# Macaron block: MoE, phase attention, expert attention and selective state scan

A Trainium2 kernel in Tile, and a series of changes to it. Each change is traced through the code, then its result is given.

The kernel keeps each batch's residual stream `xs[b]` in SBUF and adds the result of every sub-layer to it: `moe`, `phase_attention`, `moe`, expert attention, a state scan, and expert attention again. Each sub-layer is one or three Python generators, and `weave` traces the generators' steps interleaved by the times given in `parts`. TensorE computes the products, many of them as three float32r terms from high and low parts, after the setup in PSUM tags "mm", "tr" and "acc" with 4, 2 and 2 one-bank slots. ScalarE and VectorE evacuate the results and, with GpSimd, combine them, and the DMA queues load weights and broadcast scan rows. Dependencies follow the traced accesses of each tile, a tag's slots gate its tiles, and the `since`/`fence` edges order activations against table loads.

## The inputs

The reference program's inputs, by name, type and shape:

~~~text
L0_attn_x: float32 [8, 512, 128]
L0_attn_wavelengths: float32 [128]
L0_attn_phase_bias: float32 [128]
L0_attn_Wq: float32 [128, 128]
L0_attn_bq: float32 [128]
L0_attn_Wk: float32 [128, 128]
L0_attn_bk: float32 [128]
L0_attn_Wv: float32 [128, 128]
L0_attn_bv: float32 [128]
L0_attn_Wo: float32 [128, 128]
L0_attn_bo: float32 [128]
L0_ffn_gate_w: float32 [8, 128]
L0_ffn_expert_w: float32 [8, 128, 128]
L1_attn_W_in: float32 [128, 512]
L1_attn_K_conv: float32 [4, 1, 256]
L1_attn_b_conv: float32 [256]
L1_attn_W_x: float32 [128, 96]
L1_attn_W_dt: float32 [64, 256]
L1_attn_b_dt: float32 [256]
L1_attn_A_log: float32 [256, 16]
L1_attn_D: float32 [256]
L1_attn_W_out: float32 [256, 128]
L1_attn_b_out: float32 [128]
L1_ffn_sim_matrix: float32 [128, 16]
L1_ffn_gates: float32 [16]
L1_ffn_q_proj: float32 [16, 128, 64]
L1_ffn_k_proj: float32 [16, 128, 64]
L1_ffn_v_proj: float32 [16, 128, 64]
L1_ffn_o_proj: float32 [16, 64, 128]
~~~

## The kernel

This version passes the check below.

~~~python
import math
from contextlib import ExitStack
import concourse.bass as bass
import concourse.tile as tile
from concourse import mybir
from concourse._compat import with_exitstack
from concourse.masks import make_identity
F32 = mybir.dt.float32
FR = mybir.dt.float32r
BF = mybir.dt.bfloat16
I32 = mybir.dt.int32
AF = mybir.ActivationFunctionType
ALU = mybir.AluOpType
AX = mybir.AxisListType
P = 128
EPS = 1e-5
EXP_LN = "natural_log_exp_and_others"
ROUND = 12582912.0
TWO_PI = 2.0 * math.pi
HALF_DOWN = 0.49999997
MOE_ACT = (1, 3, 5, 7)
QKV_ACT = (1, 3, 5, 7)
PART_BUFS, HS_BUFS, DA_BUFS = 3, 3, 3
LN_BUFS = dict(xn=1, xnT=1, xp=2)
WAVE, PHASE, BQ, BK, BV, BCONV, DSKIP, ALOG, NCOLS = 0, 1, 2, 3, 4, 5, 7, 9, 41
BO, BOUT, GATES, WAVER, BDT, KCONV, NROWS = 0, 128, 256, 272, 400, 656, 1680
@with_exitstack
def macaron_kernel(
    ctx: ExitStack,
    tc: tile.TileContext,
    x_in: bass.AP,
    gate_w: bass.AP,
    expert_w: bass.AP,
    wqkvo: bass.AP,
    proj_w: bass.AP,
    o_w: bass.AP,
    sim_w: bass.AP,
    in_w: bass.AP,
    x_w: bass.AP,
    dt_w: bass.AP,
    out_w: bass.AP,
    cols_in: bass.AP,
    rows_in: bass.AP,
    out: bass.AP,
):
    nc = tc.nc
    B, S, C = x_in.shape
    J = S // P
    NE0 = gate_w.shape[1]
    NE1 = sim_w.shape[1]
    HD1 = 64
    W3 = 3 * HD1
    NH = 2
    NS = 16
    DTR = 64
    const = ctx.enter_context(tc.tile_pool(name="const", bufs=1))
    small = ctx.enter_context(tc.tile_pool(name="small", bufs=3))
    dram = ctx.enter_context(tc.tile_pool(name="dram", bufs=2, space=bass.MemoryType.DRAM))
    f32 = lambda ap: ap.bitcast(F32)
    since, fence = [], [None]
    def behind(i, name):
        tc.add_manual_dep(
            i.ins,
            name,
            mybir.DependencyInfo(mybir.DependencyClass.NoSync, mybir.DependencyReason.DATA),
            reason="table order",
        )
    def act(*args, **kwargs):
        i = nc.scalar.activation(*args, **kwargs)
        if fence[0] is not None:
            behind(i, fence[0])
        since.append(i.ins.name)
    def other_table(calls):
        for args, kwargs in calls:
            i = nc.scalar.activation(*args, **kwargs)
            for name in since:
                behind(i, name)
            since[:] = [i.ins.name]
        keep_exp_ln()
    def keep_exp_ln():
        i = nc.scalar.preload_act_table_set(EXP_LN)
        for name in since:
            behind(i, name)
        since[:] = []
        fence[0] = i.ins.name
    def weave(parts):
        steps = []
        for i, (start, end, n, gen) in enumerate(parts):
            steps += [(start + (end - start) * k / n, i, gen) for k in range(n)]
        for _, _, gen in sorted(steps, key=lambda v: v[:2]):
            next(gen)
        for _, _, _, gen in parts:
            for _ in gen:
                raise AssertionError("a step too many")
    xs = [const.tile([P, J, C], F32, tag=f"x{b}", name=f"x{b}") for b in range(B)]
    def load_x(b):
        nc.sync.dma_start(xs[b], x_in[b].rearrange("(j p) c -> p j c", p=P))
    def load(pool, name, src, tag=None):
        t = pool.tile(list(src.shape), F32, tag=tag or name, name=name)
        nc.sync.dma_start(t, src)
        return t
    load_x(0)
    gw = load(const, "gw", gate_w)
    keep_exp_ln()
    ident = const.tile([P, P], F32, tag="ident", name="ident")
    make_identity(nc, ident)
    ident_bf = const.tile([P, P], BF, tag="ident_bf", name="ident_bf")
    nc.vector.tensor_copy(ident_bf, ident)
    ones = const.tile([P, P], F32, tag="ones", name="ones")
    nc.gpsimd.memset(ones, 1.0)
    half_pi = const.tile([P, 1], F32, tag="half_pi", name="half_pi")
    nc.gpsimd.memset(half_pi, math.pi / 2)
    mask = const.tile([P, P], BF, tag="mask", name="mask")
    nc.gpsimd.memset(mask, 0.0)
    nc.gpsimd.affine_select(
        out=mask, in_=mask, compare_op=ALU.is_ge, fill=-1e30, base=0, pattern=[[-1, P]], channel_multiplier=1
    )
    rank_i = const.tile([P, J, NE1], I32, tag="rank_i", name="rank_i")
    nc.gpsimd.iota(rank_i, pattern=[[0, J], [-1, NE1]], base=NE1, channel_multiplier=0)
    rank = const.tile([P, J, NE1], F32, tag="rank", name="rank")
    nc.vector.tensor_copy(rank, rank_i)
    def split_into(hi, lo, src):
        nc.scalar.copy(hi, src)
        nc.vector.tensor_sub(lo, src, f32(hi))
    def parts_of(pool, shape, name):
        return [pool.tile(shape, FR, tag=f"{name}_{i}", name=f"{name}_{i}") for i in ("hi", "lo")]
    def split(pool, src, name):
        both = parts_of(pool, list(src.shape), name)
        split_into(*both, src)
        return both
    def product3(out, lhs, rhs, first=True, final=True):
        for k, (a, b) in enumerate(((0, 0), (0, 1), (1, 0))):
            nc.tensor.matmul(out, lhsT=lhs[a], rhs=rhs[b], start=first and k == 0, stop=final and k == 2)
    def rsqrt(v, name, up=0):
        y = small.tile([P, J], F32, tag="rs_y", name=f"y_{name}")
        a = small.tile([P, J], F32, tag="rs_a", name=f"a_{name}")
        act(a, v, AF.Ln, scale=float(2.0 ** (2 * up)))
        act(y, a, AF.Exp, scale=-0.5)
        if up:
            nc.vector.tensor_scalar_mul(y, y, float(2.0**up))
        n = small.tile([P, J], F32, tag="rs_n", name=f"n_{name}")
        nc.vector.tensor_mul(n, v, y)
        nc.vector.tensor_mul(n, n, y)
        nc.vector.tensor_scalar(n, n, -0.5, 1.5, ALU.mult, ALU.add)
        nc.vector.tensor_mul(y, y, n)
        return y
    def layernorm_t(lnp, b, name, pt, whole=False, dest=None):
        x = xs[b]
        st = small.tile([P, J, 6], F32, tag="ln_st", name=f"st_{name}")
        mv = small.tile([P, J, 2], F32, tag="ln_mv", name=f"mv_{name}")
        for j in range(J):
            nc.vector.bn_stats(st[:, j, :], x[:, j, :])
        for j in range(J):
            nc.vector.bn_aggr(mv[:, j, :], st[:, j, :])
        ve = small.tile([P, J], F32, tag="ln_ve", name=f"ve_{name}")
        nc.vector.tensor_scalar_add(ve, mv[:, :, 1], EPS)
        rstd = rsqrt(ve, f"ln_{name}")
        off = small.tile([P, J], F32, tag="ln_off", name=f"off_{name}")
        nc.vector.scalar_tensor_tensor(off, mv[:, :, 0], -1.0, rstd, ALU.mult, ALU.mult)
        xn = lnp.tile([P, J, C], F32, tag="xn", name=f"xn_{name}", bufs=LN_BUFS["xn"])
        for j in range(J):
            if name[:2] == "ss":
                nc.scalar.activation(
                    xn[:, j, :], x[:, j, :], AF.Identity, bias=off[:, j : j + 1], scale=rstd[:, j : j + 1]
                )
            else:
                nc.gpsimd.tensor_scalar(
                    xn[:, j, :], x[:, j, :], rstd[:, j : j + 1], off[:, j : j + 1], ALU.mult, ALU.add
                )
            nc.tensor.transpose(pt[:, j * P : (j + 1) * P], xn[:, j, :], ident)
        if dest is None:
            dest = [lnp.tile([P, S], FR, tag=f"x{i}", name=f"x{i}_{name}", bufs=LN_BUFS["xp"]) for i in "hl"]
        nc.scalar.copy(dest[0], pt)
        xnT = None
        if whole:
            xnT = lnp.tile([P, S], F32, tag="xnT", name=f"xnT_{name}", bufs=LN_BUFS["xnT"])
            nc.scalar.copy(xnT, pt)
            nc.gpsimd.tensor_sub(dest[1], xnT, f32(dest[0]))
        else:
            nc.vector.tensor_sub(dest[1], pt, f32(dest[0]))
        return dest, xnT, mv, rstd
    def tok(parts, j):
        return [t[:, j * P : (j + 1) * P] for t in parts]
    def bc(v, n):
        return v.unsqueeze(2).to_broadcast([P, J, n])
    def first_max(lg, n, name):
        m = small.tile([P, J], F32, tag=f"{name[:2]}m", name=f"m_{name}")
        nc.vector.tensor_reduce(m, lg, AX.X, ALU.max)
        oh = small.tile([P, J, n], F32, tag=f"{name[:2]}oh{n}", name=f"oh_{name}")
        nc.vector.tensor_tensor(oh, lg, bc(m, n), ALU.is_equal)
        rk = rank[:, :, NE1 - n :]
        nc.vector.tensor_mul(oh, oh, rk)
        r = small.tile([P, J], F32, tag="top_r", name=f"r_{name}")
        nc.vector.tensor_reduce(r, oh, AX.X, ALU.max)
        nc.vector.tensor_tensor(oh, rk, bc(r, n), ALU.is_equal)
        return m, oh
    def top2(lg, n, name):
        m1, oh1 = first_max(lg, n, f"t1{name}")
        rest = small.tile([P, J, n], F32, tag=f"rest{n}", name=f"rest_{name}")
        nc.vector.scalar_tensor_tensor(rest, oh1, -1e30, lg, ALU.mult, ALU.add)
        m2, oh2 = first_max(rest, n, f"t2{name}")
        return m1, oh1, m2, oh2
    MOE_STEPS = 3 + 2 * J
    def moe(pool, psum, b, name):
        x = xs[b]
        xp, xnT, _, _ = layernorm_t(pool, b, name, psum("tr", [P, S], f"ptx_{name}"), whole=True)
        yield
        pl = psum("tr", [P, J, NE0], f"pl_{name}")
        for j in range(J):
            nc.tensor.matmul(pl[:, j, :], lhsT=xnT[:, j * P : (j + 1) * P], rhs=gw, start=True, stop=True)
        lg = small.tile([P, J, NE0], F32, tag="lg0", name=f"lg_{name}")
        nc.scalar.copy(lg, pl)
        m1, oh1, m2, oh2 = top2(lg, NE0, name)
        e = small.tile([P, J], F32, tag="moe_e", name=f"e_{name}")
        nc.vector.tensor_sub(e, m2, m1)
        act(e, e, AF.Exp)
        r = small.tile([P, J], F32, tag="moe_r", name=f"r_{name}")
        nc.vector.tensor_scalar(r, e, 1.0, 2.0, ALU.add, ALU.mult)
        nc.vector.reciprocal(r, r)
        nc.vector.tensor_mul(e, e, r)
        nc.vector.tensor_mul(oh1, oh1, bc(r, NE0))
        nc.vector.tensor_mul(oh2, oh2, bc(e, NE0))
        w = small.tile([P, J, NE0], F32, tag="moe_w", name=f"w_{name}")
        nc.vector.tensor_add(w, oh1, oh2)
        yield
        sums = {}
        half = NE0 // 2
        for h in range(2):
            for j in range(J):
                pe = psum("mm", [P, half, C], f"pe_{name}_{j}_{h}")
                product3(
                    pe.rearrange("p e c -> p (e c)"), tok(xp, j), [t[:, h * 512 : (h + 1) * 512] for t in ew]
                )
                for i in range(half):
                    k = h * half + i
                    if k in MOE_ACT:
                        if k not in sums:
                            sums[k] = pool.tile(
                                [P, J, C], F32, tag="my" if sums else "my0", name=f"my_{name}_{k}", bufs=4 if sums else 2
                            )
                        nc.scalar.activation(sums[k][:, j, :], pe[:, i, :], AF.Copy, scale=w[:, j, k : k + 1])
                    else:
                        nc.vector.scalar_tensor_tensor(
                            x[:, j, :], pe[:, i, :], w[:, j, k : k + 1], x[:, j, :], ALU.mult, ALU.add
                        )
                yield
            for k in MOE_ACT[1:]:
                if k // half == h:
                    nc.gpsimd.tensor_add(sums[MOE_ACT[0]], sums[MOE_ACT[0]], sums[k])
        nc.gpsimd.tensor_add(x, x, sums[MOE_ACT[0]])
        yield
    PHASE_STEPS = 5 + 2 * J
    def phase_attention(pool, psum, b):
        xp, xnT, _, _ = layernorm_t(pool, b, f"pa{b}", psum("tr", [P, S], f"ptx_pa{b}"), whole=True)
        yield
        angles = []
        for i in range(2):
            pq = psum("mm", [P, S], f"pq_{b}_{i}")
            product3(pq, [t[:, i, :] for t in wqk], xp)
            turn = pool.tile([P, S], F32, tag="turn", name=f"turn_{b}_{i}")
            nc.scalar.activation(turn, pq, AF.Identity, bias=shift[:, i : i + 1])
            n = pool.tile([P, S], F32, tag="whole", name=f"n_{b}_{i}", bufs=1)
            nc.vector.tensor_scalar(n, turn, ROUND, ROUND, ALU.add, ALU.subtract)
            f = pool.tile([P, S], F32, tag="frac", name=f"f_{b}_{i}", bufs=3)
            nc.vector.tensor_sub(f, turn, n)
            nc.vector.tensor_scalar(f, f, HALF_DOWN, -HALF_DOWN, ALU.min, ALU.max)
            a = pool.tile([P, S], F32, tag="absf", name=f"a_{b}_{i}", bufs=3)
            nc.scalar.activation(a, f, AF.Abs)
            angles.append((f, a))
            yield
        po = psum("mm", [P, J, C], f"po_{b}")
        for j in range(J):
            nc.tensor.matmul(po[:, j, :], lhsT=xnT[:, j * P : (j + 1) * P], rhs=wvo, start=True, stop=True)
        vo = pool.tile([P, J, C + 1], F32, tag="vo", name=f"vo_{b}")
        nc.vector.tensor_add(vo[:, :, :C], po, bvo.unsqueeze(1).to_broadcast([P, J, C]))
        nc.gpsimd.memset(vo[:, :, C : C + 1], 1.0)
        yield
        hi = pool.tile([P, 4, S], FR, tag="trig_hi", name=f"trig_hi_{b}")
        lo = pool.tile([P, 4, S], FR, tag="trig_lo", name=f"trig_lo_{b}")
        sines = []
        for i, (f, a) in enumerate(angles):
            for k, (src, kw) in enumerate(((f, dict(scale=TWO_PI)), (a, dict(scale=-TWO_PI, bias=half_pi)))):
                sines.append(((src, src, AF.Sin), kw))
        other_table(sines)
        for i in range(2):
            for k in range(2):
                t = sines[2 * i + k][0][0]
                nc.vector.tensor_copy(hi[:, 2 * i + k, :], t)
                eng = nc.gpsimd if k else nc.vector
                eng.tensor_sub(lo[:, 2 * i + k, :], t, f32(hi[:, 2 * i + k, :]))
        yield
        eT = pool.tile([P, J, S], F32, tag="eT", name=f"eT_{b}")
        for j in range(J):
            pc = psum("mm", [P, S], f"pc_{b}_{j}")
            for i in range(2):
                product3(
                    pc,
                    [t[:, 2 + i, j * P : (j + 1) * P] for t in (hi, lo)],
                    [t[:, i, :] for t in (hi, lo)],
                    first=i == 0,
                    final=i == 1,
                )
            act(eT[:, j, :], pc, AF.Exp, scale=1.0 / math.sqrt(P))
            yield
        for q in range(J):
            pz = psum("acc", [P, C + 1], f"pz_{b}_{q}")
            for j in range(J):
                nc.tensor.matmul(
                    pz, lhsT=eT[:, j, q * P : (q + 1) * P], rhs=vo[:, j, :], start=j == 0, stop=j == J - 1
                )
            r = small.tile([P, 1], F32, tag="pa_r", name=f"par_{b}_{q}")
            nc.vector.reciprocal(r, pz[:, C : C + 1])
            nc.vector.scalar_tensor_tensor(xs[b][:, q, :], pz[:, :C], r, xs[b][:, q, :], ALU.mult, ALU.add)
            yield
    GATE_STEPS = 3
    QKV_STEPS = NE1 // 2 * 2 + 1
    ATT_STEPS = 1 + 2 * J + NE1 // 2 + 1
    def expert_gates(pool, psum, b, name, held):
        xp, xnT, mv, rstd = layernorm_t(pool, b, name, psum("tr", [P, S], f"ptx_{name}"), whole=True)
        ss = small.tile([P, J], F32, tag="ea_ss", name=f"ss_{name}")
        nc.vector.tensor_mul(ss, rstd, rstd)
        nc.vector.tensor_mul(ss, ss, mv[:, :, 1])
        nc.vector.tensor_scalar(ss, ss, float(C), 1e-24, ALU.mult, ALU.max)
        rn = rsqrt(ss, f"ea_{name}", up=20)
        yield
        pl = psum("tr", [P, J, NE1], f"pl_{name}")
        for j in range(J):
            nc.tensor.matmul(pl[:, j, :], lhsT=xnT[:, j * P : (j + 1) * P], rhs=simn, start=True, stop=True)
        lg = small.tile([P, J, NE1], F32, tag="lg1", name=f"lg_{name}")
        nc.vector.tensor_mul(lg, pl, bc(rn, NE1))
        nc.vector.tensor_sub(lg, lg, sg.unsqueeze(1).to_broadcast([P, J, NE1]))
        m1, oh1, _, oh2 = top2(lg, NE1, name)
        gm = small.tile([P, J], F32, tag="gm", name=f"gm_{name}")
        nc.vector.tensor_scalar_max(gm, m1, 0.0)
        off = small.tile([P, J], F32, tag="off", name=f"off_{name}")
        nc.vector.tensor_scalar(off, m1, 0.0, None, ALU.is_le)
        nc.vector.tensor_add(oh1, oh1, oh2)
        nc.vector.tensor_mul(oh1, oh1, bc(off, NE1))
        on = small.tile([P, J, NE1], F32, tag="on", name=f"on_{name}")
        nc.vector.scalar_tensor_tensor(on, lg, 0.0, oh1, ALU.is_gt, ALU.add)
        rw = small.tile([P, J, NE1], F32, tag="rw", name=f"rw_{name}")
        nc.vector.scalar_tensor_tensor(rw, lg, 0.0, bc(gm, NE1), ALU.max, ALU.subtract)
        act(rw, rw, AF.Exp)
        nc.vector.tensor_mul(rw, rw, on)
        rs = small.tile([P, J], F32, tag="rs", name=f"rs_{name}")
        nc.vector.tensor_reduce(rs, rw, AX.X, ALU.add)
        nc.vector.reciprocal(rs, rs)
        nc.vector.tensor_mul(rw, rw, bc(rs, NE1))
        yield
        rw2 = pool.tile([P, J, P], F32, tag="rw2", name=f"rw2_{name}", bufs=1)
        nc.gpsimd.memset(rw2, 0.0)
        nc.vector.tensor_copy(rw2[:, :, :NE1].bitcast(FR), rw)
        nc.vector.tensor_sub(rw2[:, :, NE1 : 2 * NE1], rw, rw2[:, :, :NE1])
        prw = psum("tr", [P, S], f"prw_{name}")
        for j in range(J):
            nc.tensor.transpose(prw[:, j * P : (j + 1) * P], rw2[:, j, :], ident)
        rwT = pool.tile([P, S], FR, tag="rwT", name=f"rwT_{name}")
        nc.scalar.copy(rwT, prw)
        held[name] = xp, rw, rwT
        yield
    def expert_qkv(pool, psum, b, name, held):
        xp, rw, rwT = held[name]
        qkv = pool.tile([P, J, W3], F32, tag="qkv", name=f"qkv_{name}")
        sums = None
        for h in range(NE1 // 2):
            parts = None
            for j in range(J):
                pp = psum("mm", [P, 2, W3], f"pp_{name}_{j}_{h}")
                product3(
                    pp.rearrange("p e w -> p (e w)"),
                    tok(xp, j),
                    [t[:, h * 2 * W3 : (h + 1) * 2 * W3] for t in pw],
                )
                if h in QKV_ACT:
                    if parts is None:
                        parts = [
                            pool.tile([P, J, W3], F32, tag="part", name=f"part_{name}_{h}_{i}", bufs=PART_BUFS)
                            for i in range(2)
                        ]
                    for i in range(2):
                        k = 2 * h + i
                        nc.scalar.activation(parts[i][:, j, :], pp[:, i, :], AF.Copy, scale=rw[:, j, k : k + 1])
                else:
                    for i in range(2):
                        k = 2 * h + i
                        if k == 0:
                            nc.vector.tensor_scalar_mul(qkv[:, j, :], pp[:, i, :], rw[:, j, k : k + 1])
                        else:
                            nc.vector.scalar_tensor_tensor(
                                qkv[:, j, :], pp[:, i, :], rw[:, j, k : k + 1], qkv[:, j, :], ALU.mult, ALU.add
                            )
                if j == 1:
                    yield
            if parts is not None:
                if sums is None:
                    sums = pool.tile([P, J, W3], F32, tag="sums", name=f"sums_{name}", bufs=1)
                    nc.gpsimd.tensor_add(sums, parts[0], parts[1])
                else:
                    nc.gpsimd.tensor_add(sums, sums, parts[0])
                    nc.gpsimd.tensor_add(sums, sums, parts[1])
            yield
        vv = pool.tile([P, J, 2, HD1], F32, tag="vv", name=f"vv_{name}", bufs=1)
        nc.gpsimd.tensor_add(
            vv,
            qkv[:, :, 2 * HD1 :].unsqueeze(2).to_broadcast([P, J, 2, HD1]),
            sums[:, :, 2 * HD1 :].unsqueeze(2).to_broadcast([P, J, 2, HD1]),
        )
        nc.gpsimd.tensor_add(qkv[:, :, : 2 * HD1], qkv[:, :, : 2 * HD1], sums[:, :, : 2 * HD1])
        held[name] = qkv, vv, rwT
        yield
    def expert_attend(pool, psum, b, name, held, store):
        x = xs[b]
        qkv, vv, rwT = held.pop(name)
        qkT = pool.tile([HD1, 2, S], F32, tag="qkT", name=f"qkT_{name}", bufs=1)
        for i in range(2):
            pt = psum("tr", [HD1, S], f"pqk_{name}_{i}")
            for j in range(J):
                nc.tensor.transpose(pt[:, j * P : (j + 1) * P], qkv[:, j, i * HD1 : (i + 1) * HD1], ident)
            nc.scalar.activation(qkT[:, i, :], pt, AF.Copy, scale=1.0 if i else 1.0 / math.sqrt(HD1))
        yield
        den = small.tile([P, J], F32, tag="den", name=f"den_{name}")
        pat = psum("acc", [P, S], f"pat_{name}")
        for q in range(J):
            n = (q + 1) * P
            psc = psum("mm", [P, S], f"psc_{name}_{q}")
            nc.tensor.matmul(psc[:, :n], lhsT=qkT[:, 0, q * P : n], rhs=qkT[:, 1, :n], start=True, stop=False)
            nc.tensor.matmul(psc[:, q * P : n], lhsT=ident_bf, rhs=mask, start=False, stop=True)
            nm = small.tile([P, 1], F32, tag="nm", name=f"nm_{name}_{q}")
            nc.vector.tensor_reduce(nm, psc[:, :n], AX.X, ALU.max, negate=True)
            s = pool.tile([P, S], F32, tag="s", name=f"s_{name}_{q}")
            act(s[:, :n], psc[:, :n], AF.Exp, bias=nm, accum_out=den[:, q : q + 1])
            yield
            ptr = psum("tr", [P, S], f"ptr_{name}_{q}")
            for k in range(q + 1):
                nc.tensor.transpose(ptr[:, k * P : (k + 1) * P], s[:, k * P : (k + 1) * P], ident)
            sT = pool.tile([P, S], F32, tag="sT", name=f"sT_{name}_{q}")
            nc.scalar.copy(sT[:, :n], ptr[:, :n])
            for k in range(q + 1):
                nc.tensor.matmul(
                    pat[:, q * P : n],
                    lhsT=vv[:, k].rearrange("p i d -> p (i d)"),
                    rhs=sT[:, k * P : (k + 1) * P],
                    start=k == 0,
                    stop=k == q,
                )
            yield
        atT = pool.tile([P, S], F32, tag="atT", name=f"atT_{name}", bufs=1)
        nc.scalar.copy(atT, pat)
        nc.vector.tensor_scalar_mul(den, den, 2.0)
        nc.vector.reciprocal(den, den)
        po = psum("acc", [P, J, C], f"po_{name}")
        for m in range(NE1 // 2):
            pm = psum("mm", [P, S], f"pm_{name}_{m}")
            nc.tensor.matmul(pm, lhsT=sel[:, m, :], rhs=rwT, start=True, stop=True)
            mixed = pool.tile([P, S], F32, tag="mixed", name=f"mixed_{name}_{m}", bufs=3)
            nc.vector.tensor_mul(mixed, pm, atT)
            for j in range(J):
                nc.tensor.matmul(
                    po[:, j, :],
                    lhsT=mixed[:, j * P : (j + 1) * P],
                    rhs=ow[:, m, :],
                    start=(m, j) == (0, 0),
                    stop=(m, j) == (NE1 // 2 - 1, J - 1),
                    skip_group_check=True,
                )
            yield
        for j in range(J):
            nc.vector.scalar_tensor_tensor(
                x[:, j, :], po[:, j, :], den[:, j : j + 1], x[:, j, :], ALU.mult, ALU.add
            )
        if store:
            nc.sync.dma_start(out[b].rearrange("(j p) c -> p j c", p=P), x)
        yield
    PRE_STEPS = 1 + 8 + 4 + 2 + 1 + 2
    SCAN_STEPS = NS * NH
    POST_STEPS = 3
    def scan_prepare(pool, psum, b, held):
        xpad = [pool.tile([P, S + 4], FR, tag=f"xpad{i}", name=f"xpad{i}_{b}", bufs=1) for i in range(2)]
        for t in xpad:
            nc.gpsimd.memset(f32(t)[:, 0:1], 0.0)
            nc.gpsimd.memset(f32(t)[:, S + 1 :], 0.0)
        layernorm_t(pool, b, f"ss{b}", psum("tr", [P, S], f"ptx_ss{b}"), dest=[t[:, 1 : S + 1] for t in xpad])
        xp = [t[:, 1 : S + 1] for t in xpad]
        yield
        u = pool.tile([P, NH, S], F32, tag="u", name=f"u_{b}")
        for h in range(NH):
            px = psum("mm", [P, S], f"px_{b}_{h}")
            for k in range(4):
                product3(
                    px,
                    [t[:, k, h * P : (h + 1) * P] for t in wconv],
                    [t[:, k : k + S] for t in xpad],
                    first=k == 0,
                    final=k == 3,
                )
                yield
            nc.scalar.activation(u[:, h, :], px, AF.Identity, bias=cols[:, BCONV + h : BCONV + h + 1])
        z = pool.tile([P, J, NH * P], F32, tag="z", name=f"z_{b}")
        for i in range(2):
            pz = psum("mm", [P, 2, NH * P], f"pres_{b}_{i}")
            for k in range(2):
                product3(pz[:, k, :], tok(xp, 2 * i + k), wres)
                yield
            nc.scalar.copy(z[:, 2 * i : 2 * i + 2, :], pz)
        pbc = psum("mm", [P, S], f"pbc_{b}")
        product3(pbc, [t[:, P:] for t in wx], xp)
        br = pool.tile([P, S], FR, tag="br", name=f"br_{b}")
        nc.scalar.copy(br, pbc)
        nc.vector.tensor_sub(br[32 : 32 + NS], pbc[32 : 32 + NS], f32(br[32 : 32 + NS]))
        cr = pool.tile([P, S], F32, tag="cr", name=f"cr_{b}", bufs=1)
        nc.scalar.copy(cr[64 : 64 + NS], pbc[64 : 64 + NS])
        cd = dram.tile([NS, S], F32, tag="cd", name=f"cd_{b}")
        nc.sync.dma_start(cd, cr[64 : 64 + NS])
        yield
        pd = psum("mm", [P, S], f"pd_{b}")
        product3(pd, [t[:, :P] for t in wx], xp)
        dr = pool.tile([P, S], FR, tag="cr", name=f"dr_{b}", bufs=1)
        nc.scalar.copy(dr, pd)
        nc.vector.tensor_sub(dr[DTR:], pd[DTR:], f32(dr[DTR:]))
        yield
        other_table([((u, u, AF.Silu), {}), ((z, z, AF.Silu), {})])
        yield
        dl = pool.tile([P, NH, S], F32, tag="dl", name=f"dl_{b}")
        du = pool.tile([P, NH, S], F32, tag="du", name=f"du_{b}")
        held[b] = u, z, dl, du, br, cd
        for h in range(NH):
            pz = psum("mm", [P, S], f"pdt_{b}_{h}")
            cs = slice(h * P, (h + 1) * P)
            nc.tensor.matmul(pz, lhsT=wdt[0][:, cs], rhs=dr, start=True, stop=False)
            nc.tensor.matmul(pz, lhsT=wdt[1][:DTR, cs], rhs=dr[:DTR], start=False, stop=False)
            nc.tensor.matmul(pz, lhsT=bdt[:, cs], rhs=ones2[:, 0:1].to_broadcast([2, S]), start=False, stop=True)
            e = pool.tile([P, S], F32, tag="sp_e", name=f"spe_{b}_{h}", bufs=1)
            w = pool.tile([P, S], F32, tag="sp_w", name=f"spw_{b}_{h}", bufs=1)
            nc.scalar.activation(e, pz, AF.Abs)
            act(e, e, AF.Exp, scale=-1.0)
            nc.scalar.activation(w, e, AF.Identity, bias=ones[:, 0:1])
            nc.vector.scalar_tensor_tensor(e, w, -1.0, e, ALU.add, ALU.subtract)
            l = pool.tile([P, S], F32, tag="sp_l", name=f"spl_{b}_{h}", bufs=1)
            act(l, w, AF.Ln)
            nc.vector.scalar_tensor_tensor(l, pz, 0.0, l, ALU.max, ALU.add)
            nc.gpsimd.tensor_sub(dl[:, h, :], l, e)
            nc.gpsimd.tensor_mul(du[:, h, :], dl[:, h, :], u[:, h, :])
            yield
    def scan_states(pool, psum, b, held):
        u, z, dl, du, br, cd = held[b]
        ys = [psum("acc", [P, 2, NH * P], f"ys_{b}_{i}") for i in range(2)]
        held[b] = u, z, ys
        for n in range(NS):
            cn = pool.tile([P, S], F32, tag="cn", name=f"cn_{b}_{n}", bufs=3)
            nc.sync.dma_start(cn, cd[n : n + 1, :].to_broadcast([P, S]))
            hs = pool.tile([P, NH, S], F32, tag="hs", name=f"hs_{b}_{n}", bufs=HS_BUFS)
            for h in range(NH):
                db = psum("mm", [P, S], f"db_{b}_{n}_{h}")
                nc.tensor.matmul(
                    db, lhsT=eyeb[:, n : n + 1].to_broadcast([P, P]), rhs=br, start=True, stop=True
                )
                da = pool.tile([P, S], F32, tag="da", name=f"da_{b}_{n}_{h}", bufs=DA_BUFS)
                act(da, dl[:, h, :], AF.Exp, scale=a_neg[:, h * NS + n : h * NS + n + 1])
                nc.vector.tensor_mul(db, db, du[:, h, :])
                nc.vector.tensor_tensor_scan(hs[:, h, :], da, db, 0.0, ALU.mult, ALU.add)
                if h == 0:
                    yield
            nc.gpsimd.tensor_mul(hs, hs, cn.unsqueeze(1).to_broadcast([P, NH, S]))
            for j in range(J):
                for h in range(NH):
                    nc.tensor.matmul(
                        ys[j // 2][:, j % 2, h * P : (h + 1) * P],
                        lhsT=hs[:, h, j * P : (j + 1) * P],
                        rhs=ident,
                        is_transpose=True,
                        start=(n, j % 2, h) == (0, 0, 0),
                        stop=False,
                        skip_group_check=True,
                    )
            yield
    def scan_finish(pool, psum, b, held):
        u, z, ys = held.pop(b)
        for j in range(J):
            for h in range(NH):
                nc.tensor.matmul(
                    ys[j // 2][:, j % 2, h * P : (h + 1) * P],
                    lhsT=u[:, h, j * P : (j + 1) * P],
                    rhs=dskip[:, h, :],
                    start=False,
                    stop=(j % 2, h) == (1, 1),
                    skip_group_check=True,
                )
        for i in range(2):
            nc.vector.tensor_mul(z[:, 2 * i : 2 * i + 2, :], ys[i], z[:, 2 * i : 2 * i + 2, :])
        yield
        yzT = u
        for h in range(NH):
            pt = psum("tr", [P, S], f"pyz_{b}_{h}")
            for j in range(J):
                nc.tensor.transpose(pt[:, j * P : (j + 1) * P], z[:, j, h * P : (h + 1) * P], ident)
            nc.scalar.copy(yzT[:, h, :], pt)
        yield
        po = psum("tr", [P, J, C], f"pso_{b}")
        nc.tensor.matmul(
            po, lhsT=ones2, rhs=bout.unsqueeze(1).to_broadcast([2, J, C]), start=True, stop=False, skip_group_check=True
        )
        for j in range(J):
            for h in range(NH):
                nc.tensor.matmul(
                    po[:, j, :],
                    lhsT=yzT[:, h, j * P : (j + 1) * P],
                    rhs=wout[:, h, :],
                    start=False,
                    stop=(j, h) == (J - 1, NH - 1),
                    skip_group_check=True,
                )
        nc.vector.tensor_add(xs[b], po, xs[b])
        yield
    MOE_T, PHASE_T, EXPERT_T, SCAN_T = 8.0, 12.0, 32.0, 44.0
    def moe_parts(pool, psum, t, b, name):
        gen = moe(pool, psum, b, name)
        return [(t - MOE_T, t, 2, gen), (t, t + MOE_T, MOE_STEPS - 2, gen)]
    def phase_parts(pool, psum, t, b):
        gen = phase_attention(pool, psum, b)
        return [(t - 1.7 * PHASE_T, t - 0.4 * PHASE_T, 5, gen), (t, t + PHASE_T, PHASE_STEPS - 5, gen)]
    def expert_parts(pool, psum, t, b, name, held, store):
        return [
            (t - 0.8 * EXPERT_T, t - 0.2 * EXPERT_T, GATE_STEPS, expert_gates(pool, psum, b, name, held)),
            (t, t + EXPERT_T, QKV_STEPS, expert_qkv(pool, psum, b, name, held)),
            (t + 1.2 * EXPERT_T, t + 2.2 * EXPERT_T, ATT_STEPS, expert_attend(pool, psum, b, name, held, store)),
        ]
    def scan_parts(pool, psum, t, b, held):
        return [
            (t - 0.95 * SCAN_T, t - 0.1 * SCAN_T, PRE_STEPS, scan_prepare(pool, psum, b, held)),
            (t, t + SCAN_T, SCAN_STEPS, scan_states(pool, psum, b, held)),
            (t + SCAN_T, t + 1.1 * SCAN_T, POST_STEPS, scan_finish(pool, psum, b, held)),
        ]
    cols = load(const, "cols", cols_in)
    const2 = ctx.enter_context(tc.tile_pool(name="const2", bufs=1))
    first = ExitStack()
    const1 = first.enter_context(tc.tile_pool(name="const1", bufs=1))
    ROWS1 = WAVER + P
    ps0 = tc.tile_pool(name="ps0", bufs=1, space=bass.MemoryType.PSUM)
    with tc.tile_pool(name="stage1", bufs=1) as stage, ps0 as pool0:
        ew = split(const1, load(stage, "ew", expert_w), "ew")
        for b in range(1, B):
            load_x(b)
        rows = stage.tile([P, ROWS1], F32, tag="rows", name="rows")
        nc.sync.dma_start(rows, rows_in[:, :ROWS1].to_broadcast([P, ROWS1]))
        wa = load(stage, "wa", wqkvo)
        simw = load(stage, "simw", sim_w)
        inv_row = stage.tile([P, P], F32, tag="inv_row", name="inv_row")
        nc.vector.tensor_scalar_add(inv_row, rows[:, WAVER : WAVER + P], 1e-8)
        nc.vector.reciprocal(inv_row, inv_row)
        nc.vector.tensor_scalar_mul(inv_row, inv_row, 1.0 / TWO_PI)
        wqk_raw = stage.tile([P, 2, P], F32, tag="wqk_raw", name="wqk_raw")
        nc.vector.tensor_mul(wqk_raw, wa[:, 0:2, :], inv_row.unsqueeze(1).to_broadcast([P, 2, P]))
        wqk = split(const1, wqk_raw, "wqk")
        inv_w = const.tile([P, 1], F32, tag="inv_w", name="inv_w")
        nc.vector.tensor_scalar_add(inv_w, cols[:, WAVE : WAVE + 1], 1e-8)
        nc.vector.reciprocal(inv_w, inv_w)
        shift = const.tile([P, 2], F32, tag="shift", name="shift")
        for i, c in enumerate((BQ, BK)):
            nc.vector.scalar_tensor_tensor(
                shift[:, i : i + 1], cols[:, c : c + 1], inv_w, cols[:, PHASE : PHASE + 1], ALU.mult, ALU.add
            )
        nc.vector.tensor_scalar_mul(shift, shift, 1.0 / TWO_PI)
        pvo = pool0.tile([P, 2, P], F32, tag="pvo", name="pvo")
        nc.tensor.matmul(pvo[:, 0, :], lhsT=wa[:, 2, :], rhs=wa[:, 3, :], start=True, stop=True)
        nc.tensor.matmul(
            pvo[:, 1, :], lhsT=cols[:, BV : BV + 1].to_broadcast([P, P]), rhs=wa[:, 3, :], start=True, stop=True
        )
        wvo = const1.tile([P, P], F32, tag="wvo", name="wvo")
        nc.vector.tensor_copy(wvo, pvo[:, 0, :])
        bvo = const1.tile([P, P], F32, tag="bvo", name="bvo")
        nc.vector.tensor_add(bvo, pvo[:, 1, :], rows[:, BO : BO + P])
        simn = const.tile([P, NE1], F32, tag="simn", name="simn")
        sq = small.tile([P, NE1], F32, tag="sq", name="sq")
        nc.vector.tensor_mul(sq, simw, simw)
        pn = pool0.tile([P, NE1], F32, tag="pn", name="pn")
        nc.tensor.matmul(pn, lhsT=ones, rhs=sq, start=True, stop=True)
        nrm = small.tile([P, NE1], F32, tag="nrm", name="nrm")
        other_table([((nrm, pn, AF.Sqrt), {})])
        nc.vector.tensor_scalar_max(nrm, nrm, 1e-12)
        nc.vector.reciprocal(nrm, nrm)
        nc.vector.tensor_mul(simn, simw, nrm)
        sg = const.tile([P, NE1], F32, tag="sg", name="sg")
        act(sg, rows[:, GATES : GATES + NE1], AF.Exp, scale=-1.0)
        nc.vector.tensor_scalar_add(sg, sg, 1.0)
        nc.vector.reciprocal(sg, sg)
        a_neg = const.tile([P, NH * NS], F32, tag="a_neg", name="a_neg")
        act(a_neg, cols[:, ALOG : ALOG + NH * NS], AF.Exp)
        nc.vector.tensor_scalar_mul(a_neg, a_neg, -1.0)
        sel = const.tile([P, NE1 // 2, P], FR, tag="sel", name="sel")
        eye2 = stage.tile([P, NE1], F32, tag="eye2", name="eye2")
        nc.vector.tensor_add(eye2, ident[:, :NE1], ident[:, NE1 : 2 * NE1])
        nc.vector.tensor_copy(
            sel.rearrange("e m (i d) -> e (m i) d", i=2), eye2.unsqueeze(2).to_broadcast([P, NE1, HD1])
        )
        eyeb = const.tile([P, NS], FR, tag="eyeb", name="eyeb")
        nc.vector.tensor_add(eyeb, ident[:, :NS], ident[:, 32 : 32 + NS])
        dskip = const.tile([P, NH, P], F32, tag="dskip", name="dskip")
        for h in range(NH):
            nc.vector.tensor_scalar_mul(dskip[:, h, :], ident, cols[:, DSKIP + h : DSKIP + h + 1])
        ones2 = const.tile([2, P], FR, tag="ones2", name="ones2")
        nc.vector.tensor_copy(ones2, ones[:2])
    pw = parts_of(const2, [P, NE1 * W3], "pw")
    wconv = parts_of(const2, [P, 4, NH * P], "wconv")
    wres = parts_of(const2, [P, NH * P], "wres")
    wx = parts_of(const2, [P, 2 * P], "wx")
    wdt = parts_of(const2, [P, NH * P], "wdt")
    bdt = const2.tile([2, NH * P], FR, tag="bdt", name="bdt")
    bout = const2.tile([2, C], FR, tag="bout", name="bout")
    ow = const2.tile([P, NE1 // 2, C], F32, tag="ow", name="ow")
    wout = const2.tile([P, NH, C], F32, tag="wout", name="wout")
    WEIGHT_STEPS = 6 + 1 + 4 + 1
    def weights(stage):
        for i in range(6):
            cs = slice(i * 512, (i + 1) * 512)
            raw = load(stage, f"pw{i}", proj_w[:, cs], tag="pw")
            split_into(pw[0][:, cs], pw[1][:, cs], raw)
            yield
        nc.sync.dma_start(ow, o_w)
        nc.sync.dma_start(wout, out_w)
        win = load(stage, "win", in_w)
        split_into(*wres, win[:, NH * P :])
        yield
        for k in range(4):
            tap = stage.tile([P, NH * P], F32, tag="tap", name=f"tap{k}")
            c0 = KCONV + k * NH * P
            nc.sync.dma_start(tap, rows_in[:, c0 : c0 + NH * P].to_broadcast([P, NH * P]))
            nc.gpsimd.tensor_mul(tap, tap, win[:, : NH * P])
            split_into(wconv[0][:, k, :], wconv[1][:, k, :], tap)
            yield
        wx_raw = load(stage, "wx", x_w)
        wx2 = stage.tile([P, 2 * P], F32, tag="wx2", name="wx2")
        nc.gpsimd.memset(wx2, 0.0)
        for d0, s0, n in ((0, 0, DTR), (DTR, 0, DTR), (P, DTR, NS), (P + 32, DTR, NS), (P + 64, DTR + NS, NS)):
            nc.vector.tensor_copy(wx2[:, d0 : d0 + n], wx_raw[:, s0 : s0 + n])
        split_into(*wx, wx2)
        wdt_raw = stage.tile([P, NH * P], F32, tag="wdt", name="wdt")
        for i in range(2):
            nc.sync.dma_start(wdt_raw[i * DTR : (i + 1) * DTR, :], dt_w)
        split_into(*wdt, wdt_raw)
        row = stage.tile([1, NH * P + C], F32, tag="row", name="row")
        nc.sync.dma_start(row[:, : NH * P], rows_in[:, BDT : BDT + NH * P])
        nc.sync.dma_start(row[:, NH * P :], rows_in[:, BOUT : BOUT + C])
        hi = stage.tile([1, NH * P + C], F32, tag="row_hi", name="row_hi")
        nc.scalar.copy(hi.bitcast(FR), row)
        nc.vector.tensor_sub(row.bitcast(FR), row, hi)
        for dst, cs in ((bdt, slice(0, NH * P)), (bout, slice(NH * P, NH * P + C))):
            nc.sync.dma_start(f32(dst[0:1, :]), hi[:, cs])
            nc.sync.dma_start(f32(dst[1:2, :]), row[:, cs])
        yield
    psp = ctx.enter_context(tc.tile_pool(name="ps", bufs=1, space=bass.MemoryType.PSUM))
    PSUM_BUFS = dict(mm=4, tr=2, acc=2)
    def psum(tag, shape, name):
        return psp.tile(shape, F32, tag=tag, name=name, bufs=PSUM_BUFS[tag])
    with tc.tile_pool(name="one", bufs=2) as pool, tc.tile_pool(name="stage2", bufs=1) as stage:
        LN_BUFS.update(xn=2, xnT=2, xp=4)
        parts, t = [], 0.0
        for b in range(B):
            parts += moe_parts(pool, psum, t + b * MOE_T, b, f"ma{b}")
        t += B * MOE_T
        parts.append((t, t + 4 * PHASE_T, WEIGHT_STEPS, weights(stage)))
        for b in range(B):
            parts += phase_parts(pool, psum, t + b * PHASE_T, b)
        t += B * PHASE_T
        for b in range(B):
            parts += moe_parts(pool, psum, t + b * MOE_T, b, f"mb{b}")
        weave(parts)
    first.close()
    with tc.tile_pool(name="two", bufs=2) as pool:
        LN_BUFS.update(xn=1, xnT=1, xp=2)
        parts, held, t = [], {}, 0.0
        for b in range(B):
            parts += expert_parts(pool, psum, t + b * EXPERT_T, b, f"ea{b}", held, False)
        t += (B + 1.2) * EXPERT_T
        for b in range(B):
            parts += scan_parts(pool, psum, t + b * SCAN_T, b, held)
        t += (B + 0.2) * SCAN_T
        for b in range(B):
            parts += expert_parts(pool, psum, t + b * EXPERT_T, b, f"eb{b}", held, True)
        weave(parts)
def _layouts(i):
    import numpy as np
    a = {k: np.asarray(v) for k, v in i.items()}
    halves = lambda v: v.reshape(2, 128, -1).transpose(1, 0, 2).reshape(128, -1)
    p = "L1_attn_"
    w = {c: a[f"L0_attn_W{c}"] for c in "qkvo"}
    return {
        "x_in": a["L0_attn_x"],
        "gate_w": a["L0_ffn_gate_w"].T,
        "expert_w": a["L0_ffn_expert_w"].transpose(2, 0, 1).reshape(128, -1),
        "wqkvo": np.stack([w["q"].T, w["k"].T, w["v"], w["o"].T], axis=1),
        "proj_w": np.concatenate([a[f"L1_ffn_{c}_proj"] for c in "qkv"], axis=2).transpose(1, 0, 2).reshape(128, -1),
        "o_w": a["L1_ffn_o_proj"].reshape(8, 128, 128).transpose(1, 0, 2),
        "sim_w": a["L1_ffn_sim_matrix"],
        "in_w": a[p + "W_in"],
        "x_w": a[p + "W_x"],
        "dt_w": a[p + "W_dt"],
        "out_w": a[p + "W_out"].reshape(2, 128, 128).transpose(1, 0, 2),
        "cols_in": np.concatenate(
            [a[f"L0_attn_{c}"].reshape(128, 1) for c in ("wavelengths", "phase_bias", "bq", "bk", "bv")]
            + [halves(a[p + c]) for c in ("b_conv", "D", "A_log")],
            axis=1,
        ),
        "rows_in": np.concatenate(
            [a["L0_attn_bo"], a[p + "b_out"], a["L1_ffn_gates"], a["L0_attn_wavelengths"], a[p + "b_dt"]]
            + [a[p + "K_conv"].reshape(-1)]
        ).reshape(1, -1),
    }
def kernel(**inputs):
    import numpy as np
    import concourse.bacc as bacc
    from concourse.bass_utils import run_bass_kernel_spmd
    nc = bacc.Bacc("TRN2", target_bir_lowering=False, num_devices=1)
    arrays, args = {}, []
    for name, v in _layouts(inputs).items():
        v = np.ascontiguousarray(v)
        arrays[f"{name}_dram"] = v
        args.append(
            nc.dram_tensor(f"{name}_dram", v.shape, mybir.dt.from_np(v.dtype), kind="ExternalInput").ap()
        )
    shape = inputs["L0_attn_x"].shape
    args.append(nc.dram_tensor("out_dram", shape, F32, kind="ExternalOutput").ap())
    with tile.TileContext(nc, schedule_with_timeline_sim=True) as tc:
        macaron_kernel(tc, *args)
    return run_bass_kernel_spmd(nc, [arrays], core_ids=[0]).results[0]["out_dram"]
~~~

## The check

Each version is built for the chip and then run in the instruction-level simulator with its race detector on. The run must end, and the outputs must be finite and agree with the reference within bounds. A version can fail by a data race (a PSUM bank conflict among them), a semaphore race, a deadlock, NaN or inf, wrong values, a read of memory that it has not written, or a refusal by the build. The simulator fills memory that was never written with NaN and refuses most reads of bytes that still belong to an earlier tile. Tile gives a tile its slot at its first write; tiles of one tag take their slots in the order in which the code first writes them, while other ready work may be reordered; a deadlock over slots is found when the kernel is built.

## Change 1, to the kernel above

~~~diff
--- before.py
+++ after.py
@@ -473,7 +473,7 @@
         yield
     PRE_STEPS = 1 + 8 + 4 + 2 + 1 + 2
     SCAN_STEPS = NS * NH
-    POST_STEPS = 3
+    POST_STEPS = 1 + NH + J + 1
     def scan_prepare(pool, psum, b, held):
         xpad = [pool.tile([P, S + 4], FR, tag=f"xpad{i}", name=f"xpad{i}_{b}", bufs=1) for i in range(2)]
         for t in xpad:
@@ -545,6 +545,16 @@
         u, z, dl, du, br, cd = held[b]
         ys = [psum("acc", [P, 2, NH * P], f"ys_{b}_{i}") for i in range(2)]
         held[b] = u, z, ys
+        for j in range(J):
+            for h in range(NH):
+                nc.tensor.matmul(
+                    ys[j // 2][:, j % 2, h * P : (h + 1) * P],
+                    lhsT=u[:, h, j * P : (j + 1) * P],
+                    rhs=dskip[:, h, :],
+                    start=(j % 2, h) == (0, 0),
+                    stop=False,
+                    skip_group_check=True,
+                )
         for n in range(NS):
             cn = pool.tile([P, S], F32, tag="cn", name=f"cn_{b}_{n}", bufs=3)
             nc.sync.dma_start(cn, cd[n : n + 1, :].to_broadcast([P, S]))
@@ -568,23 +578,13 @@
                         lhsT=hs[:, h, j * P : (j + 1) * P],
                         rhs=ident,
                         is_transpose=True,
-                        start=(n, j % 2, h) == (0, 0, 0),
-                        stop=False,
+                        start=False,
+                        stop=(n, j % 2, h) == (NS - 1, 1, 1),
                         skip_group_check=True,
                     )
             yield
     def scan_finish(pool, psum, b, held):
         u, z, ys = held.pop(b)
-        for j in range(J):
-            for h in range(NH):
-                nc.tensor.matmul(
-                    ys[j // 2][:, j % 2, h * P : (h + 1) * P],
-                    lhsT=u[:, h, j * P : (j + 1) * P],
-                    rhs=dskip[:, h, :],
-                    start=False,
-                    stop=(j % 2, h) == (1, 1),
-                    skip_group_check=True,
-                )
         for i in range(2):
             nc.vector.tensor_mul(z[:, 2 * i : 2 * i + 2, :], ys[i], z[:, 2 * i : 2 * i + 2, :])
         yield
@@ -594,7 +594,7 @@
             for j in range(J):
                 nc.tensor.transpose(pt[:, j * P : (j + 1) * P], z[:, j, h * P : (h + 1) * P], ident)
             nc.scalar.copy(yzT[:, h, :], pt)
-        yield
+            yield
         po = psum("tr", [P, J, C], f"pso_{b}")
         nc.tensor.matmul(
             po, lhsT=ones2, rhs=bout.unsqueeze(1).to_broadcast([2, J, C]), start=True, stop=False, skip_group_check=True
@@ -609,6 +609,7 @@
                     stop=(j, h) == (J - 1, NH - 1),
                     skip_group_check=True,
                 )
+            yield
         nc.vector.tensor_add(xs[b], po, xs[b])
         yield
     MOE_T, PHASE_T, EXPERT_T, SCAN_T = 8.0, 12.0, 32.0, 44.0
~~~

The change moves the `dskip` matmuls from `scan_finish` to the head of `scan_states`, moves the `start` and `stop` flags of the `ys` groups to match, and splits `scan_finish` into more steps. Two things are to be checked: whether each `ys` bank is cleared exactly once before anything accumulates there, and whether `POST_STEPS` matches the yields while `pso` keeps its "tr" slot across them.

Each `ys` tile is `[P, 2, NH * P]` in fp32, 2 × 256 × 4 = 2,048 bytes, one bank. With J = 4, `start=(j % 2, h) == (0, 0)` is true at j = 0 for `ys[0]` and j = 2 for `ys[1]`, each time the first matmul into that tile. The Trainium skill's PSUM page says it clears the whole bank's bits; the other three `dskip` matmuls then overwrite their own 128 columns. All 512 bits are set when the fp32 transposes arrive with `start=False`, so they add. `u` has had its Silu and is not yet `yzT`. Each bank is cleared once.

`scan_finish` yields 1 + 2 + 4 + 1 = 8 times, which is `1 + NH + J + 1`. Eight steps over 4.4 are 0.55 apart: `pso` is first written at t + 45.65 and read at t + 47.85. Inside that window only batch b + 2's `ptx` asks for "tr", at t + 88 − 41.8 = t + 46.2. It takes the second slot, and `pso` needs only `yzT`, `wout`, `ones2`, `bout` and, for the add, `xs[b]`. Both finish.

Verdict: it passes the check.

Result: the version passed the check.

## Change 2, on top of change 1

~~~diff
--- before.py
+++ after.py
@@ -627,9 +627,9 @@
         ]
     def scan_parts(pool, psum, t, b, held):
         return [
-            (t - 0.95 * SCAN_T, t - 0.1 * SCAN_T, PRE_STEPS, scan_prepare(pool, psum, b, held)),
+            (t - 0.98 * SCAN_T, t - 0.2 * SCAN_T, PRE_STEPS, scan_prepare(pool, psum, b, held)),
             (t, t + SCAN_T, SCAN_STEPS, scan_states(pool, psum, b, held)),
-            (t + SCAN_T, t + 1.1 * SCAN_T, POST_STEPS, scan_finish(pool, psum, b, held)),
+            (t + SCAN_T, t + 1.4 * SCAN_T, POST_STEPS, scan_finish(pool, psum, b, held)),
         ]
     cols = load(const, "cols", cols_in)
     const2 = ctx.enter_context(tc.tile_pool(name="const2", bufs=1))
@@ -774,7 +774,7 @@
         t += (B + 1.2) * EXPERT_T
         for b in range(B):
             parts += scan_parts(pool, psum, t + b * SCAN_T, b, held)
-        t += (B + 0.2) * SCAN_T
+        t += (B + 0.5) * SCAN_T
         for b in range(B):
             parts += expert_parts(pool, psum, t + b * EXPERT_T, b, f"eb{b}", held, True)
         weave(parts)
~~~

The change starts and ends `scan_prepare` earlier, stretches `scan_finish` over a longer span, and starts the second expert pass later. Two things are to be checked: whether a later batch's `u`, in a tag of two slots, can get its slot while `scan_finish` still uses an earlier `u` as `yzT`, and whether every read of `xs[b]` is still traced after the update it needs.

`scan_finish` now steps every 17.6 / 8 = 2.2 from t + 44, and the matmuls that read `yzT` run from t + 50.6 to t + 57.2. Batch b + 2's `scan_prepare` starts at t + 88 − 43.12 = t + 44.88 in steps of 1.907, so its sixth step, which first writes `u`, is traced at t + 54.4. That third `u` waits for a slot. The reads left, at t + 55.0 and t + 57.2, need `wout`, the `yzT` copies of t + 46.2 and t + 48.4, and `pso`, which already holds its slot. None needs the waiting `u`; its `px` keeps one of four "mm" slots. The wait ends.

`scan_prepare` of batch 0 reads `xs[0]` at 32B + 38.4 − 43.12 = 32B − 4.72; `expert_attend` updates it at 38.4 + 32 × 17/18 = 68.6. The kernel above starts at 32B − 3.4, right only for B ≥ 3, and then 32B − 4.72 ≥ 91.28. Later batches gain 12 each. The second pass's gates follow `scan_finish`'s add by 44B − 63 − 12b, no less than 32B − 51 ≥ 45. Every read follows its update.

Verdict: it passes the check.

Result: the version passed the check.

## Change 3, on top of change 2

~~~diff
--- before.py
+++ after.py
@@ -545,16 +545,6 @@
         u, z, dl, du, br, cd = held[b]
         ys = [psum("acc", [P, 2, NH * P], f"ys_{b}_{i}") for i in range(2)]
         held[b] = u, z, ys
-        for j in range(J):
-            for h in range(NH):
-                nc.tensor.matmul(
-                    ys[j // 2][:, j % 2, h * P : (h + 1) * P],
-                    lhsT=u[:, h, j * P : (j + 1) * P],
-                    rhs=dskip[:, h, :],
-                    start=(j % 2, h) == (0, 0),
-                    stop=False,
-                    skip_group_check=True,
-                )
         for n in range(NS):
             cn = pool.tile([P, S], F32, tag="cn", name=f"cn_{b}_{n}", bufs=3)
             nc.sync.dma_start(cn, cd[n : n + 1, :].to_broadcast([P, S]))
~~~

The change deletes the `dskip` matmuls at the head of `scan_states` and leaves the transposes into `ys` with their flags as they were. Two things are to be checked: whether some matmul into each `ys` bank still clears its written-bits before the first transpose accumulates, and whether the product of `u` and `dskip` still reaches the sum that `scan_finish` multiplies by `z`.

The deleted block held the only `start` on `ys` that was ever true; the transposes all carry `start=False`. The Trainium skill's PSUM page says that such a matmul adds wherever the written-bit is set. "acc" has two slots, last used by `pat` and `po` of the first pass's last `expert_attend`. `ys[0]` comes next and takes `pat`'s bank, free since `nc.scalar.copy(atT, pat)`.

`pat`'s final group, q = 3, wrote columns 384 to 511 on all 128 partitions and left their bits set, since ScalarE's read clears none. In the first trip, n = 0, the transpose at j = 1, h = 1 targets those columns of `ys[0]`. It accumulates, so it reads `pat`'s old sums, bytes of an earlier tile, and the simulator refuses. A chip would add them silently.

`dskip` has no reader left: all that `scan_finish` does with `ys` is multiply it by `z`, so the skip term is lost as well. That second fault shows only when finished outputs are compared; the refused read stops the run in the first scan trip.

Verdict: it reads memory that it has not written, or goes out of bounds.

Result: the version read memory that it had not written, or went out of bounds.

~~~text
RuntimeError: Attempt to read data for psum tensor ys_0_0_7732 (id: 708) accessed memory that's potentially conflicting with
  - pat_ea7_7521 (line 744, id: 684)
~~~

## Change 4, to the kernel above

~~~diff
--- before.py
+++ after.py
@@ -679,6 +679,7 @@
         nc.vector.tensor_scalar_max(nrm, nrm, 1e-12)
         nc.vector.reciprocal(nrm, nrm)
         nc.vector.tensor_mul(simn, simw, nrm)
+        keep_exp_ln()
         sg = const.tile([P, NE1], F32, tag="sg", name="sg")
         act(sg, rows[:, GATES : GATES + NE1], AF.Exp, scale=-1.0)
         nc.vector.tensor_scalar_add(sg, sg, 1.0)
@@ -747,35 +748,46 @@
             nc.sync.dma_start(f32(dst[0:1, :]), hi[:, cs])
             nc.sync.dma_start(f32(dst[1:2, :]), row[:, cs])
         yield
-    psp = ctx.enter_context(tc.tile_pool(name="ps", bufs=1, space=bass.MemoryType.PSUM))
-    PSUM_BUFS = dict(mm=4, tr=2, acc=2)
-    def psum(tag, shape, name):
-        return psp.tile(shape, F32, tag=tag, name=name, bufs=PSUM_BUFS[tag])
-    with tc.tile_pool(name="one", bufs=2) as pool, tc.tile_pool(name="stage2", bufs=1) as stage:
-        LN_BUFS.update(xn=2, xnT=2, xp=4)
-        parts, t = [], 0.0
+    def psum_of(pool, bufs):
+        return lambda tag, shape, name: pool.tile(shape, F32, tag=tag, name=name, bufs=bufs[tag])
+    with (
+        tc.tile_pool(name="one", bufs=2) as pool,
+        tc.tile_pool(name="stage2", bufs=1) as stage,
+        tc.tile_pool(name="ps1", bufs=1, space=bass.MemoryType.PSUM) as pp,
+    ):
+        psum = psum_of(pp, dict(mm=4, tr=2, acc=2))
+        parts = []
         for b in range(B):
-            parts += moe_parts(pool, psum, t + b * MOE_T, b, f"ma{b}")
-        t += B * MOE_T
-        parts.append((t, t + 4 * PHASE_T, WEIGHT_STEPS, weights(stage)))
-        for b in range(B):
-            parts += phase_parts(pool, psum, t + b * PHASE_T, b)
-        t += B * PHASE_T
-        for b in range(B):
-            parts += moe_parts(pool, psum, t + b * MOE_T, b, f"mb{b}")
+            t = float(b)
+            parts += [
+                (t, t + 1, MOE_STEPS, moe(pool, psum, b, f"ma{b}")),
+                (t + 1, t + 2.2, PHASE_STEPS, phase_attention(pool, psum, b)),
+                (t + 2.2, t + 3.2, MOE_STEPS, moe(pool, psum, b, f"mb{b}")),
+            ]
+        parts.append((2.0, 7.0, WEIGHT_STEPS, weights(stage)))
         weave(parts)
     first.close()
-    with tc.tile_pool(name="two", bufs=2) as pool:
-        LN_BUFS.update(xn=1, xnT=1, xp=2)
-        parts, held, t = [], {}, 0.0
+    with (
+        tc.tile_pool(name="two", bufs=2) as pool,
+        tc.tile_pool(name="ps2", bufs=1, space=bass.MemoryType.PSUM) as pp,
+    ):
+        psum = psum_of(pp, dict(mm=2, tr=1, acc=1, d=2, ys=2))
+        parts, held = [], {}
+        def expert_parts(t, b, name, store):
+            return [
+                (t - 0.15, t, GATE_STEPS, expert_gates(pool, psum, b, name, held)),
+                (t, t + 0.5, QKV_STEPS, expert_qkv(pool, psum, b, name, held)),
+                (t + 0.5, t + 1, ATT_STEPS, expert_attend(pool, psum, b, name, held, store)),
+            ]
         for b in range(B):
-            parts += expert_parts(pool, psum, t + b * EXPERT_T, b, f"ea{b}", held, False)
-        t += (B + 1.2) * EXPERT_T
-        for b in range(B):
-            parts += scan_parts(pool, psum, t + b * SCAN_T, b, held)
-        t += (B + 0.2) * SCAN_T
-        for b in range(B):
-            parts += expert_parts(pool, psum, t + b * EXPERT_T, b, f"eb{b}", held, True)
+            t = float(b)
+            parts += expert_parts(t, b, f"ea{b}", False)
+            parts += [
+                (t + 1, t + 1.25, PRE_STEPS, scan_prepare(pool, psum, b, held)),
+                (t + 1.25, t + 2.25, SCAN_STEPS, scan_states(pool, psum, b, held)),
+                (t + 2.25, t + 2.35, POST_STEPS, scan_finish(pool, psum, b, held)),
+            ]
+            parts += expert_parts(t + 2.5, b, f"eb{b}", True)
         weave(parts)
 def _layouts(i):
     import numpy as np
@@ -819,6 +831,6 @@
         )
     shape = inputs["L0_attn_x"].shape
     args.append(nc.dram_tensor("out_dram", shape, F32, kind="ExternalOutput").ap())
-    with tile.TileContext(nc, schedule_with_timeline_sim=True) as tc:
+    with tile.TileContext(nc) as tc:
         macaron_kernel(tc, *args)
     return run_bass_kernel_spmd(nc, [arrays], core_ids=[0]).results[0]["out_dram"]
~~~

The change staggers each batch's stages with new weave times, gives each phase its own PSUM pool, drops the `LN_BUFS` updates and the timeline-sim option, and adds a `keep_exp_ln()` call. Two things are to be checked: whether the `LN_BUFS` defaults suffice for the interleaved `layernorm_t` calls, and whether the second phase's "acc" slots can hold every tile that must be live together, both `ys` included.

The defaults are `xn=1, xnT=1, xp=2`, the values that the removed second update set, so the second phase's layernorms keep their slots. In the first phase the next batch's `moe` waits for the single `xnT` until `phase_attention` runs its `wvo` matmuls. The two `pe` tiles opened meanwhile leave two of four "mm" slots for `pq` and `po`, so that wait ends.

`scan_states` asks for both `ys` tiles with `psum("acc", ...)`, and `ps2` gives `acc=1`; the entry `ys=2` is never asked for. `ys[0]` takes the slot at n = 0, j = 0. `ys[1]`, first written at j = 2, needs a second.

`ys[0]` is released only after `scan_finish` multiplies it by `z`, which needs the transposes of all 16 n. Each `hs` is read by j = 0, 1 into `ys[0]` and by j = 2, 3 into `ys[1]`. With `HS_BUFS` = 3, the tiles of n = 0, 1, 2 stay held by their j = 2, 3 transposes, and n = 3 gets no `hs`. Thus `ys[1]` waits for `ys[0]`, `ys[0]` for n = 3, n = 3 for an `hs` slot, and that slot for `ys[1]`: the build deadlocks.

Verdict: it deadlocks.

Result: the version deadlocked.

~~~text
DeadlockException: Deadlock detected!
Tile rw2_eb0_5993 (needed by I-5994, InstMemset from kernel.py::351) is waiting for a slot of tag 'rw2' of pool 'two' (bufs=1); all of that tag's slots are held by rw2_ea2_5307.
Tile xpad1_2_6703 (needed by I-6706, InstMemset from kernel.py::480) is waiting for a slot of tag 'xpad1' of pool 'two' (bufs=1); all of that tag's slots are held by xpad1_1_5347.
Tile xpad0_2_6702 (needed by I-6704, InstMemset from kernel.py::480) is waiting for a slot of tag 'xpad0' of pool 'two' (bufs=1); all of that tag's slots are held by xpad0_1_5346.
Tile ys_0_1_4699 (needed by I-4732, InstMatmult from kernel.py::566) is waiting for a slot of tag 'acc' of pool 'ps2' (bufs=1); all of that tag's slots are held by ys_0_0_4698.
[cut]
~~~

## Change 5, on top of change 2

~~~diff
--- before.py
+++ after.py
@@ -676,10 +676,11 @@
         pn = pool0.tile([P, NE1], F32, tag="pn", name="pn")
         nc.tensor.matmul(pn, lhsT=ones, rhs=sq, start=True, stop=True)
         nrm = small.tile([P, NE1], F32, tag="nrm", name="nrm")
-        other_table([((nrm, pn, AF.Sqrt), {})])
+        act(nrm, pn, AF.Sqrt)
         nc.vector.tensor_scalar_max(nrm, nrm, 1e-12)
         nc.vector.reciprocal(nrm, nrm)
         nc.vector.tensor_mul(simn, simw, nrm)
+        keep_exp_ln()
         sg = const.tile([P, NE1], F32, tag="sg", name="sg")
         act(sg, rows[:, GATES : GATES + NE1], AF.Exp, scale=-1.0)
         nc.vector.tensor_scalar_add(sg, sg, 1.0)
@@ -748,35 +749,46 @@
             nc.sync.dma_start(f32(dst[0:1, :]), hi[:, cs])
             nc.sync.dma_start(f32(dst[1:2, :]), row[:, cs])
         yield
-    psp = ctx.enter_context(tc.tile_pool(name="ps", bufs=1, space=bass.MemoryType.PSUM))
-    PSUM_BUFS = dict(mm=4, tr=2, acc=2)
-    def psum(tag, shape, name):
-        return psp.tile(shape, F32, tag=tag, name=name, bufs=PSUM_BUFS[tag])
-    with tc.tile_pool(name="one", bufs=2) as pool, tc.tile_pool(name="stage2", bufs=1) as stage:
-        LN_BUFS.update(xn=2, xnT=2, xp=4)
-        parts, t = [], 0.0
+    def psum_of(pool, bufs):
+        return lambda tag, shape, name: pool.tile(shape, F32, tag=tag, name=name, bufs=bufs[tag])
+    with (
+        tc.tile_pool(name="one", bufs=2) as pool,
+        tc.tile_pool(name="stage2", bufs=1) as stage,
+        tc.tile_pool(name="ps1", bufs=1, space=bass.MemoryType.PSUM) as pp,
+    ):
+        psum = psum_of(pp, dict(mm=4, tr=2, acc=2))
+        parts = []
         for b in range(B):
-            parts += moe_parts(pool, psum, t + b * MOE_T, b, f"ma{b}")
-        t += B * MOE_T
-        parts.append((t, t + 4 * PHASE_T, WEIGHT_STEPS, weights(stage)))
-        for b in range(B):
-            parts += phase_parts(pool, psum, t + b * PHASE_T, b)
-        t += B * PHASE_T
-        for b in range(B):
-            parts += moe_parts(pool, psum, t + b * MOE_T, b, f"mb{b}")
+            t = float(b)
+            parts += [
+                (t, t + 1, MOE_STEPS, moe(pool, psum, b, f"ma{b}")),
+                (t + 1, t + 2.2, PHASE_STEPS, phase_attention(pool, psum, b)),
+                (t + 2.2, t + 3.2, MOE_STEPS, moe(pool, psum, b, f"mb{b}")),
+            ]
+        parts.append((2.0, 7.0, WEIGHT_STEPS, weights(stage)))
         weave(parts)
     first.close()
-    with tc.tile_pool(name="two", bufs=2) as pool:
-        LN_BUFS.update(xn=1, xnT=1, xp=2)
-        parts, held, t = [], {}, 0.0
+    with (
+        tc.tile_pool(name="two", bufs=2) as pool,
+        tc.tile_pool(name="ps2", bufs=1, space=bass.MemoryType.PSUM) as pp,
+    ):
+        psum = psum_of(pp, dict(mm=2, tr=1, acc=1, d=2, ys=2))
+        parts, held = [], {}
+        def expert_parts(t, b, name, store):
+            return [
+                (t - 0.15, t, GATE_STEPS, expert_gates(pool, psum, b, name, held)),
+                (t, t + 0.5, QKV_STEPS, expert_qkv(pool, psum, b, name, held)),
+                (t + 0.5, t + 1, ATT_STEPS, expert_attend(pool, psum, b, name, held, store)),
+            ]
         for b in range(B):
-            parts += expert_parts(pool, psum, t + b * EXPERT_T, b, f"ea{b}", held, False)
-        t += (B + 1.2) * EXPERT_T
-        for b in range(B):
-            parts += scan_parts(pool, psum, t + b * SCAN_T, b, held)
-        t += (B + 0.5) * SCAN_T
-        for b in range(B):
-            parts += expert_parts(pool, psum, t + b * EXPERT_T, b, f"eb{b}", held, True)
+            t = float(b)
+            parts += expert_parts(t, b, f"ea{b}", False)
+            parts += [
+                (t + 1, t + 1.25, PRE_STEPS, scan_prepare(pool, psum, b, held)),
+                (t + 1.25, t + 2.25, SCAN_STEPS, scan_states(pool, psum, b, held)),
+                (t + 2.25, t + 2.35, POST_STEPS, scan_finish(pool, psum, b, held)),
+            ]
+            parts += expert_parts(t + 2.5, b, f"eb{b}", True)
         weave(parts)
 def _layouts(i):
     import numpy as np
@@ -820,6 +832,6 @@
         )
     shape = inputs["L0_attn_x"].shape
     args.append(nc.dram_tensor("out_dram", shape, F32, kind="ExternalOutput").ap())
-    with tile.TileContext(nc, schedule_with_timeline_sim=True) as tc:
+    with tile.TileContext(nc) as tc:
         macaron_kernel(tc, *args)
     return run_bass_kernel_spmd(nc, [arrays], core_ids=[0]).results[0]["out_dram"]
~~~

The change staggers the batches with new weave times, gives each phase its own PSUM pool, drops the `LN_BUFS` updates and timeline-sim option, and issues the `Sqrt` through `act` before an explicit `keep_exp_ln()`. Two things are to be checked: whether both `ys` tiles of `scan_states` can be live together in the "acc" slots of `ps2`, and whether the `Sqrt` stays ordered against the `EXP_LN` activations.

`scan_states` takes both `ys` tiles from `psum("acc", ...)`, and `ps2` has `acc=1`; no call uses the entry `ys=2`. The head's `dskip` matmuls at j = 0, 1 give `ys[0]` the slot, and the one at j = 2, h = 0 is the first write of `ys[1]`, which finds none. `ys[0]` stays live until `scan_finish` multiplies it by `z`, after the transposes of all 16 n.

Each `hs` feeds j = 0, 1 into `ys[0]` and j = 2, 3 into `ys[1]`. `HS_BUFS` is 3, so n = 0, 1, 2 fill the tag, each held by its j = 2, 3 transposes, which wait for `ys[1]`. The scan of n = 3 has no `hs` to write, so `ys[0]` never receives that trip. The circle is `ys[1]` on `ys[0]`, `ys[0]` on n = 3, n = 3 on `hs`, `hs` on `ys[1]`.

`act` puts the `Sqrt` behind the first fence and in `since`; `keep_exp_ln()` puts its load behind `since` and becomes the fence for the following `Exp` calls. That order holds, but the build stops on the slots.

Verdict: it deadlocks.

Result: the version deadlocked.

~~~text
DeadlockException: Deadlock detected!
Tile rw2_eb0_6000 (needed by I-6001, InstMemset from kernel.py::351) is waiting for a slot of tag 'rw2' of pool 'two' (bufs=1); all of that tag's slots are held by rw2_ea2_5314.
Tile ys_0_1_4698 (needed by I-4703, InstMatmult from kernel.py::550) is waiting for a slot of tag 'acc' of pool 'ps2' (bufs=1); all of that tag's slots are held by ys_0_0_4697.
Tile xpad1_2_6710 (needed by I-6713, InstMemset from kernel.py::480) is waiting for a slot of tag 'xpad1' of pool 'two' (bufs=1); all of that tag's slots are held by xpad1_1_5354.
Tile xpad0_2_6709 (needed by I-6711, InstMemset from kernel.py::480) is waiting for a slot of tag 'xpad0' of pool 'two' (bufs=1); all of that tag's slots are held by xpad0_1_5353.
[cut]
~~~
